# A change to a kernel

A Trainium2 kernel in Tile for eight cores. Each change is traced through the code before it is run; then its result is given, and at the end why.

## The inputs

From the reference program:

~~~python
kernel_name = 'mk_xattn_ffn_d1_seqx_r8_882644'
~~~

The reference program's inputs, by name, type and shape, before any split over the cores:

~~~text
x: bfloat16 [1, 1024, 128]
ctx_768: bfloat16 [1, 6404, 96]
L0_xattn_q_w: bfloat16 [128, 128]
L0_xattn_q_b: bfloat16 [128]
L0_xattn_k_w: bfloat16 [96, 128]
L0_xattn_k_b: bfloat16 [128]
L0_xattn_v_w: bfloat16 [96, 128]
L0_xattn_v_b: bfloat16 [128]
L0_xattn_ln_g: bfloat16 [128]
L0_xattn_ln_b: bfloat16 [128]
L0_xattn_tln_g: bfloat16 [96]
L0_xattn_tln_b: bfloat16 [96]
L0_ffn_norm_w: bfloat16 [128]
L0_ffn_w1: bfloat16 [512, 128]
L0_ffn_w3: bfloat16 [512, 128]
L0_ffn_w2: bfloat16 [128, 512]
L0_ffn_gate_w: bfloat16 [8, 128]
L0_ffn_a1: bfloat16 [8, 16, 128]
L0_ffn_b1: bfloat16 [8, 512, 16]
L0_ffn_a3: bfloat16 [8, 16, 128]
L0_ffn_b3: bfloat16 [8, 512, 16]
L0_ffn_a2: bfloat16 [8, 16, 512]
L0_ffn_b2: bfloat16 [8, 128, 16]
~~~

## The kernel

This version passes the check below.

~~~python
import contextlib
import struct
import concourse.bass as bass
import concourse.tile as tile
from concourse import mybir
F32 = mybir.dt.float32
BF16 = mybir.dt.bfloat16
F16 = mybir.dt.float16
I32 = mybir.dt.int32
ALU = mybir.AluOpType
ACTF = mybir.ActivationFunctionType
PSUM = bass.MemoryType.PSUM
H, DH, D, L, T, E = 16, 8, 128, 96, 128, 8
NT = 50
NL = 10
NO = 5
KW, VW = NO * 128, NO * 144
LOCAL = [(0, 2), (2, 6), (6, 10)]
SHIFT = -16.0
WARM0 = 6
WARM1 = 6
NLAST = 16
LO, HI = 1e-30, 1e25
SH2 = struct.unpack("<f", struct.pack("<I", 0xB800B800))[0]
ONE2 = struct.unpack("<f", struct.pack("<I", 0x3C003C00))[0]
def input_shard_spec():
    ranks = ("core_a", "core_b", "hbm")
    spec = {"x": (None, ranks, None)}
    for nm in ("a1", "b1", "a3", "b3", "a2", "b2"):
        spec["L0_ffn_" + nm] = (ranks, None, None)
    return spec
def kernel(tc, ins, outs):
    with contextlib.ExitStack() as st:
        _body(tc, ins, outs, st)
def _body(tc, ins, outs, st):
    nc = tc.nc
    x, ctx = ins["x"], ins["ctx_768"]
    out = outs[0]
    cpool = st.enter_context(tc.tile_pool(name="const", bufs=1))
    wpool = st.enter_context(tc.tile_pool(name="work", bufs=3))
    ppool = st.enter_context(tc.tile_pool(name="probs", bufs=4))
    def ct(shape, dt, name):
        return cpool.tile(shape, dt, name=name)
    def mm(o, lhsT, rhs, start=True, stop=True, **kw):
        return nc.tensor.matmul(o, lhsT, rhs, start=start, stop=stop, **kw)
    def ts(o, i, s1, s2, op0, op1=None):
        if op1 is None:
            return nc.vector.tensor_scalar(out=o, in0=i, scalar1=s1, scalar2=None, op0=op0)
        return nc.vector.tensor_scalar(out=o, in0=i, scalar1=s1, scalar2=s2, op0=op0, op1=op1)
    st.enter_context(tc.manual_schedule())
    x_sb = ct([T, D], BF16, "x_sb")
    ctx_sb = ct([128, NL, L], BF16, "ctx_sb")
    own_sb = ct([128, NO, L], BF16, "own_sb")
    ctx_v = ctx[0, 0:NL * 128].rearrange("(p j) l -> p j l", p=128)
    rows = ct([1, 6, 128], BF16, "rows")
    wq = ct([D, D], BF16, "wq")
    wk = ct([L, D], BF16, "wk")
    wv = ct([L, D], BF16, "wv")
    def row(eng, i, nm, n):
        eng.dma_start(out=rows[:, i, 0:n], in_=ins[nm][:].unsqueeze(0))
    nc.sync.dma_start(out=x_sb[:], in_=x[0])
    nc.scalar.dma_start(out=ctx_sb[:, 0:6], in_=ctx_v[:, 0:6])
    row(nc.sync, 0, "L0_xattn_ln_g", 128)
    row(nc.scalar, 1, "L0_xattn_ln_b", 128)
    nc.sync.dma_start(out=wk[:], in_=ins["L0_xattn_k_w"][:, :])
    nc.sync.dma_start(out=wq[:], in_=ins["L0_xattn_q_w"][:, :])
    nc.sync.dma_start(out=wv[:], in_=ins["L0_xattn_v_w"][:, :])
    pid = nc.sync.partition_id()
    nc.sync.dma_start(out=own_sb[:], in_=ctx[0, bass.ds(pid * (NO * 128) + NL * 128, NO * 128)].rearrange("(p j) l -> p j l", p=128))
    nc.sync.dma_start(out=ctx_sb[:, 6:10], in_=ctx_v[:, 6:10])
    row(nc.sync, 5, "L0_ffn_norm_w", 128)
    vb_row = ct([1, D], BF16, "vb_row")
    nc.sync.dma_start(out=vb_row[:], in_=ins["L0_xattn_v_b"][:].unsqueeze(0))
    c4 = ct([4, L], BF16, "c4")
    nc.sync.dma_start(out=c4[:], in_=ctx[0, 6400:6404])
    w1 = ct([128, 4, D], BF16, "w1")
    w3 = ct([128, 4, D], BF16, "w3")
    w2 = ct([D, 512], BF16, "w2")
    gw = ct([8, D], BF16, "gw")
    a1 = ct([16, D], BF16, "a1")
    a3 = ct([16, D], BF16, "a3")
    a2 = ct([16, 512], BF16, "a2")
    b1 = ct([128, 4, 16], BF16, "b1")
    b3 = ct([128, 4, 16], BF16, "b3")
    b2 = ct([128, 16], BF16, "b2")
    nc.sync.dma_start(out=w1[:], in_=ins["L0_ffn_w1"][:, :].rearrange("(a p) d -> p a d", p=128))
    nc.sync.dma_start(out=a1[:], in_=ins["L0_ffn_a1"][0])
    nc.sync.dma_start(out=b1[:], in_=ins["L0_ffn_b1"][0].rearrange("(a p) r -> p a r", p=128))
    nc.sync.dma_start(out=gw[:], in_=ins["L0_ffn_gate_w"][:, :])
    nc.sync.dma_start(out=w3[:], in_=ins["L0_ffn_w3"][:, :].rearrange("(a p) d -> p a d", p=128))
    nc.sync.dma_start(out=a3[:], in_=ins["L0_ffn_a3"][0])
    nc.sync.dma_start(out=b3[:], in_=ins["L0_ffn_b3"][0].rearrange("(a p) r -> p a r", p=128))
    nc.sync.dma_start(out=w2[:], in_=ins["L0_ffn_w2"][:, :])
    nc.sync.dma_start(out=a2[:], in_=ins["L0_ffn_a2"][0])
    nc.sync.dma_start(out=b2[:], in_=ins["L0_ffn_b2"][0])
    col = ct([128, 128], F32, "col")
    rowf = ct([128, 1], F32, "rowf")
    rowi = ct([128, 1], I32, "rowi")
    mhalf = ct([128, 8], F32, "mhalf")
    eps2 = ct([128, 1], F32, "eps2")
    ones = ct([128, 128], BF16, "ones")
    zer = ct([128, 512], BF16, "zer")
    warm = ct([128, 1], F32, "warm")
    cT = ct([128, NL, 128], F16, "cT")
    vA = ct([128, NL, H, DH + 1], F16, "vA")
    cTo = ct([128, NO, 128], F16, "cTo")
    vAo = ct([128, NO, H, DH + 1], F16, "vAo")
    cTa = ct([128, 8, KW], F16, "cTa")
    vAa = ct([128, 8, VW], F16, "vAa")
    U = [ct([128, 512], F16, "U%d" % i) for i in range(4)]
    nc.gpsimd.iota(rowf[:], pattern=[[0, 1]], base=0, channel_multiplier=1, allow_small_or_imprecise_dtypes=True)
    nc.gpsimd.iota(col[:], pattern=[[1, 128]], base=0, channel_multiplier=0, allow_small_or_imprecise_dtypes=True)
    nc.gpsimd.iota(rowi[:], pattern=[[0, 1]], base=0, channel_multiplier=1)
    nc.gpsimd.memset(ones[:], 1.0)
    row(nc.gpsimd, 2, "L0_xattn_q_b", 128)
    row(nc.gpsimd, 3, "L0_xattn_tln_g", 96)
    row(nc.gpsimd, 4, "L0_xattn_tln_b", 96)
    nc.gpsimd.memset(mhalf[:], -0.5)
    nc.gpsimd.memset(eps2[:], 1e-11)
    nc.vector.memset(zer[:].bitcast(F32), 0.0)
    nc.vector.memset(warm[:], 0.0)
    nc.scalar.activation(warm[:], warm[:], ACTF.Exp)
    def kT(j):
        if j < NL:
            return cT[:, j]
        r, k = divmod(j - NL, NO)
        return cTa[:, r, k * 128:(k + 1) * 128]
    def vE(j, h):
        if j < NL:
            return vA[:, j, h]
        r, k = divmod(j - NL, NO)
        o = k * 144 + h * 9
        return vAa[:, r, o:o + 9]
    ident = ct([128, 128], BF16, "ident")
    identh = ct([128, 128], F16, "identh")
    ts(identh[:], col[:], rowf[:], None, ALU.is_equal)
    ts(ident[:], col[:], rowf[:], None, ALU.is_equal)
    sh = ct([128, 3], I32, "sh")
    ts(sh[:, 0:1], rowi[:], 3, 3, ALU.logical_shift_right, ALU.bitwise_and)
    ts(sh[:, 1:2], rowi[:], 4, None, ALU.logical_shift_right)
    ts(sh[:, 2:3], rowi[:], 3, None, ALU.logical_shift_right)
    shf = ct([128, 3], F32, "shf")
    nc.vector.tensor_copy(out=shf[:], in_=sh[:])
    mask4 = ct([128, 4], F32, "mask4")
    ts(mask4[:], col[:, 0:4], shf[:, 0:1], None, ALU.is_equal)
    s_st = contextlib.ExitStack()
    psA = s_st.enter_context(tc.tile_pool(name="psA", bufs=1, space=PSUM))
    up = contextlib.ExitStack()
    ps0 = up.enter_context(tc.tile_pool(name="ps0", bufs=1, space=PSUM))
    pools = {}
    def newS():
        return pools["S"].tile([128, 1536], F32, name="S")
    def newM():
        return pools["M"].tile([128, 512], F32, name="m")
    ACC = {}
    def new_acc(pool):
        ACC[0] = pool.tile([128, 512], F32, name="acc")
        mm(ACC[0][:, 0:144], zer[:, 0:128], zer[:, 0:144], start=True, stop=False, skip_group_check=True)
    new_acc(psA)
    def stats_dve(src, n, eps_mul, eps_add, tag):
        s6 = wpool.tile([128, 6], F32, name="s6" + tag)
        mv = wpool.tile([128, 2], F32, name="mv" + tag)
        ve = wpool.tile([128, 1], F32, name="ve" + tag)
        r = wpool.tile([128, 1], F32, name="r" + tag)
        nc.vector.bn_stats(out=s6[0:n], in_=src)
        nc.vector.bn_aggr(out=mv[0:n], in_=s6[0:n])
        nc.gpsimd.tensor_scalar(out=ve[0:n], in0=mv[0:n, 1:2], scalar1=eps_mul, scalar2=eps_add, op0=ALU.mult, op1=ALU.add)
        nc.gpsimd.tensor_tensor(out=r[0:n], in0=ve[0:n], in1=mhalf[0:n, 0:1], op=ALU.pow)
        return mv, r
    GST = {}
    PREP = {g: (ctx_sb[:, a:b], cT[:, a:b], vA[:, a:b], b - a) for g, (a, b) in enumerate(LOCAL)}
    PREP["own"] = (own_sb[:], cTo[:], vAo[:], NO)
    def g_stats(g, part=None):
        src, _, _, n = PREP[g]
        if part in (None, 0):
            s6 = wpool.tile([128, NO, 6], F32, name="s6g")
            mv = wpool.tile([128, NO, 2], F32, name="mvg")
            r = wpool.tile([128, NO], F32, name="rg")
            GST[g] = (mv, r, s6)
        mv, r, s6 = GST[g]
        for k in range(n) if part is None else (range(0, n // 2), range(n // 2, n), ())[part]:
            nc.vector.bn_stats(out=s6[:, k], in_=src[:, k])
        if part in (None, 2):
            ve = wpool.tile([128, NO], F32, name="veg")
            for k in range(n):
                nc.vector.bn_aggr(out=mv[:, k], in_=s6[:, k])
            nc.gpsimd.tensor_scalar(out=ve[:, 0:n], in0=mv[:, 0:n, 1], scalar1=1e-5, scalar2=None, op0=ALU.add)
            nc.gpsimd.tensor_tensor(out=r[:, 0:n], in0=ve[:, 0:n], in1=mhalf[:, 0:n], op=ALU.pow)
    def g_norm(g):
        src, _, _, n = PREP[g]
        mv, r, _ = GST[g]
        cn = wpool.tile([128, NO, L], F16, name="cn")
        for k in range(n):
            ts(cn[:, k], src[:, k], mv[:, k, 0:1], r[:, k:k + 1], ALU.subtract, ALU.mult)
        GST[g] = cn
    def g_T(g, p1=None):
        _, dst, _, n = PREP[g]
        cn = GST[g]
        act = p1 is not None
        p1 = p1 or newM()
        p1b = p1[:].bitcast(F16)
        for k in range(n):
            nc.tensor.transpose(p1b[0:L, k * 128:(k + 1) * 128], cn[:, k], identh[:])
        o, i = dst[0:L].rearrange("p j n -> p (j n)"), p1b[0:L, 0:n * 128]
        if act:
            nc.scalar.activation(o, i, ACTF.Identity, bias=cols[0:L, 4:5], scale=cols[0:L, 3:4])
        else:
            ts(o, i, cols[0:L, 3:4], cols[0:L, 4:5], ALU.mult, ALU.add)
    def g_V(g, a=0, b=None):
        _, cTg, dst, n = PREP[g]
        b = n if b is None else b
        p3 = newM()
        for k in range(a, b):
            mm(p3[:, (k - a) * 128:(k - a + 1) * 128], cTg[0:L, k], wv[:])
        nc.vector.tensor_copy(out=dst[:, a:b, :, 0:DH], in_=p3[:, 0:(b - a) * 128].rearrange("p (j h d) -> p j h d", j=b - a, h=H))
    mvx, rx = stats_dve(x_sb[:], 128, 1.0 + 1e-5, 1e-10, "x")
    g_stats(0)
    p0 = [ps0.tile([128, 512], F32, name="p0_%d" % i) for i in range(7)]
    pT, pG, pTT, pus = p0[0], p0[1], p0[2], p0[3:7]
    pcol = pTT[:, 500:508]
    pTh = pT[:].bitcast(F16)
    def fill(p, n, w=128):
        for k in range(n):
            mm(p[:, 0:w], zer[:, 0:128], zer[:, 0:w])
    fill(pus[0], WARM0, 512)
    fill(pus[0], 2)
    cols = ct([128, 6], F32, "cols")
    def pc(i, n):
        mm(pcol[0:n, i:i + 1], rows[:, i, 0:n], ones[0:1, 0:1])
    wkm = ct([128, 4, L], BF16, "wkm")
    xn = ct([T, D], F16, "xn")
    xnT = ct([D, T], F16, "xnT")
    qT = ct([128, 128], F16, "qT")
    isq = float(1.0 / (8.0 ** 0.5))
    wkp = pG[:].bitcast(BF16)[:, 512:512 + L]
    nc.tensor.transpose(wkp, wk[:], ident[0:L, 0:L])
    pc(0, 128)
    pc(1, 128)
    for j in range(4):
        nc.scalar.activation(wkm[:, j], wkp, ACTF.Copy, scale=mask4[:, j:j + 1])
    ts(xn[:], x_sb[:], mvx[:, 0:1], rx[:], ALU.subtract, ALU.mult)
    fill(pus[0], 1)
    nc.tensor.transpose(pTh[:, 0:128], xn[:], identh[:])
    nc.vector.tensor_copy(out=cols[:, 0:2], in_=pcol[:, 0:2])
    g_stats(1, 0)
    pc(2, 128)
    ts(xnT[:], pTh[:, 0:128], cols[:, 0:1], cols[:, 1:2], ALU.mult, ALU.add)
    ts(cols[:, 2:3], pcol[:, 2:3], isq, None, ALU.mult)
    fill(pus[0], 4)
    mm(pT[:, 128:256], wq[:], xnT[:])
    nc.scalar.activation(qT[:], pT[:, 128:256], ACTF.Identity, bias=cols[:, 2:3], scale=isq)
    pc(3, 96)
    pc(4, 96)
    g_norm(0)
    nc.vector.tensor_copy(out=cols[0:L, 3:5], in_=pcol[0:L, 3:5])
    for i in range(4):
        nc.gpsimd.memset(U[i][96:128].bitcast(F32), SH2)
    nc.gpsimd.memset(cT[96:128, 0:6].bitcast(F32), ONE2)
    fill(pus[0], 1)
    g_T(0, pTT)
    for j in range(4):
        for i in range(4):
            pu = pT if i == 0 and j >= 2 else pus[i]
            mm(pu[0:L, j * 128:(j + 1) * 128], wkm[32 * i:32 * i + 32, j], qT[32 * i:32 * i + 32])
    fill(pG, 7)
    g_stats(1, 1)
    g_stats(1, 2)
    nc.vector.tensor_copy(out=U[0][0:L, 0:256], in_=pus[0][0:L, 0:256])
    nc.scalar.copy(out=U[0][0:L, 256:512], in_=pT[0:L, 256:512])
    nc.vector.tensor_copy(out=U[1][0:L], in_=pus[1][0:L])
    nc.scalar.copy(out=U[2][0:L], in_=pus[2][0:L])
    nc.vector.tensor_copy(out=U[3][0:L], in_=pus[3][0:L])
    up.close()
    pools["S"] = s_st.enter_context(tc.tile_pool(name="psS", bufs=2, space=PSUM, reuse_waits="tile"))
    pools["M"] = s_st.enter_context(tc.tile_pool(name="psM", bufs=1, space=PSUM, reuse_waits="tile"))
    nc.gpsimd.memset(vA[:, :, :, DH:DH + 1], 1.0)
    nc.gpsimd.memset(cT[96:128, 6:NL].bitcast(F32), ONE2)
    nc.gpsimd.memset(cTo[96:128].bitcast(F32), ONE2)
    nc.gpsimd.memset(vAo[:, :, :, DH:DH + 1], 1.0)
    units = [(j, i) for j in range(NT - NLAST) for i in range(4)] + [(j, i) for i in range(4) for j in range(NT - NLAST, NT)]
    blocks = [units[0:1], units[1:2], units[2:3], units[3:5]] + [units[k:k + 3] for k in range(5, 200, 3)]
    PS = {}
    PR = {}
    def QK(b):
        ps = newS()
        for u, (j, i) in enumerate(blocks[b]):
            mm(ps[:, u * 512:(u + 1) * 512], kT(j), U[i][:])
        PS[b] = ps
    def EXP(b):
        n = len(blocks[b])
        pr = ppool.tile([128, 1536], BF16, name="pr")
        nc.scalar.activation(pr[:, 0:n * 512], PS[b][:, 0:n * 512], ACTF.Exp)
        PR[b] = pr
    def AV(b):
        pr = PR[b]
        for u, (j, i) in enumerate(blocks[b]):
            for hh in range(4):
                h = i * 4 + hh
                mm(ACC[0][:, h * 9:h * 9 + 9], pr[:, (u * 4 + hh) * 128:(u * 4 + hh + 1) * 128], vE(j, h), start=False, stop=False, skip_group_check=True)
    L4 = {}
    c4T = ct([128, 4], F16, "c4T")
    def l4a():
        L4["s"] = stats_dve(c4[:], 4, 1.0, 1e-5, "c4")
        m4s = wpool.tile([64, 1], I32, name="m4s")
        m4f = wpool.tile([64, 1], F32, name="m4f")
        m4 = wpool.tile([64, H], BF16, name="m4")
        maskh = wpool.tile([128, H], BF16, name="maskh")
        ts(m4s[:], rowi[0:64], 2, None, ALU.logical_shift_right)
        nc.vector.tensor_copy(out=m4f[:], in_=m4s[:])
        ts(m4[:], col[0:64, 0:16], m4f[:], None, ALU.is_equal)
        ts(maskh[:], col[:, 0:16], shf[:, 2:3], None, ALU.is_equal)
        L4["m4"], L4["maskh"] = m4, maskh
    def l4b():
        mv, r = L4["s"]
        cn = wpool.tile([4, L], F16, name="cn4")
        ts(cn[:], c4[:], mv[0:4, 0:1], r[0:4], ALU.subtract, ALU.mult)
        p1 = newM()
        p1b = p1[:].bitcast(F16)
        nc.tensor.transpose(p1b[0:L, 0:4], cn[:], identh[0:4, 0:4])
        nc.vector.memset(c4T[96:128], 1.0)
        ts(c4T[0:L], p1b[0:L, 0:4], cols[0:L, 3:4], cols[0:L, 4:5], ALU.mult, ALU.add)
        cr = wpool.tile([L, H, 4], F16, name="cr4")
        nc.vector.tensor_copy(out=cr[:], in_=c4T[0:L].unsqueeze(1).to_broadcast([L, H, 4]))
        L4["cr"] = cr
    def l4c():
        cr = L4["cr"][:].rearrange("p h n -> p (h n)")
        p = newM()
        mm(p[:, 0:64], wk[:], cr)
        mm(p[0:64, 128:256], cr, wv[:])
        k4 = wpool.tile([D, H, 4], F16, name="k4")
        nc.vector.tensor_tensor(out=k4[:], in0=p[:, 0:64].rearrange("p (h n) -> p h n", h=H), in1=L4["maskh"][:].unsqueeze(2).to_broadcast([128, H, 4]), op=ALU.mult)
        v4 = wpool.tile([64, H, 9], F16, name="v4")
        m4 = L4["m4"]
        nc.vector.tensor_tensor(out=v4[:, :, 0:8], in0=p[0:64, 128:256].rearrange("p (h d) -> p h d", h=H), in1=m4[:].unsqueeze(2).to_broadcast([64, H, 8]), op=ALU.mult)
        nc.vector.tensor_copy(out=v4[:, :, 8], in_=m4[:])
        L4["k4"], L4["v4"] = k4, v4
    shc = ct([128, 1], F32, "shc")
    def l4d():
        p = newM()
        mm(p[0:64, 0:128], L4["k4"][:].rearrange("p h n -> p (h n)"), qT[:])
        pr = wpool.tile([64, 128], BF16, name="pr4")
        nc.scalar.activation(pr[:], p[0:64, 0:128], ACTF.Exp, bias=shc[0:64])
        mm(ACC[0][:, 0:144], pr[:], L4["v4"][:].rearrange("p h d -> p (h d)"), start=False, stop=False, skip_group_check=True)
    wo = ct([128, 3, 512], BF16, "wo")
    wa = ct([128, 8, 3, 512], BF16, "wa")
    gT = ct([D, 8], F32, "gT")
    xb = ct([T, D], F32, "xb")
    identf = ct([128, 128], F32, "identf")
    bT = ct([16, 3, 512], BF16, "bT")
    def f_xb():
        nc.vector.tensor_copy(out=identf[:], in_=ident[:])
        p = newM()
        mm(p[:, 0:128], ones[0:1, 0:128], vb_row[:])
        nc.vector.tensor_add(out=xb[:], in0=p[:, 0:128], in1=x_sb[:])
    def f_gate():
        p = newM()
        pb = p[:].bitcast(BF16)
        mm(p[:, 256:257], rows[:, 5], ones[0:1, 0:1])
        nc.tensor.transpose(pb[:, 0:8], gw[:], ident[0:8, 0:8])
        nc.vector.tensor_copy(out=cols[:, 5:6], in_=p[:, 256:257])
        ts(gT[:], pb[:, 0:8], cols[:, 5:6], None, ALU.mult)
    def f_bT(i, b):
        def go():
            p = newM()
            pb = p[:].bitcast(BF16)
            for k in range(4):
                nc.tensor.transpose(pb[0:16, k * 128:(k + 1) * 128], b[:, k], ident[:])
            ts(bT[:, i], pb[0:16, 0:512], 2.0, None, ALU.mult)
        return go
    def f_b2T():
        p = newM()
        pb = p[:].bitcast(BF16)
        nc.tensor.transpose(pb[0:16, 0:128], b2[:], ident[:])
        ts(bT[:, 2, 0:128], pb[0:16, 0:128], 2.0, None, ALU.mult)
    def pieces(piece, evac):
        box = []
        def go(k):
            def run():
                if k == 0:
                    box.append(newM())
                piece(box[0], k)
                if k == 3:
                    evac(box[0])
            return run
        return [go(k) for k in range(4)]
    def f_W(i, w, a):
        def piece(p, k):
            o = p[:, k * 128:(k + 1) * 128]
            mm(o, a[:], bT[:, i, k * 128:(k + 1) * 128], start=True, stop=False)
            mm(o, w[:, k], ident[:], start=False, stop=True)
        return pieces(piece, lambda p: ts(wo[:, i], p[:], cols[:, 5:6], None, ALU.mult))
    def f_W2():
        def piece(p, k):
            o = p[:, k * 128:(k + 1) * 128]
            mm(o, a2[:, k * 128:(k + 1) * 128], bT[:, 2, 0:128], start=True, stop=False)
            mm(o, w2[:, k * 128:(k + 1) * 128], ident[:], start=False, stop=True)
        return pieces(piece, lambda p: nc.vector.tensor_copy(out=wo[:, 2], in_=p[:]))
    ranks = [list(range(8))]
    def share(dst, src):
        with tc.collective(replica_groups=ranks, shared_outs=[dst], sems=1) as cc:
            (recv,) = cc.sems
            inc = cc.remote_dma_broadcast_einops(dst, src, remote_sem=recv, repeat="R p f -> S p R f")
            cc.wait_inc(recv, inc, acquire=[dst])
    def f_share():
        share(wa[:].rearrange("p r i f -> p r (i f)"), wo[:].rearrange("p i f -> p (i f)"))
    rec = ct([128, H], F32, "rec")
    x2 = ct([T, D], F32, "x2")
    s6f = ct([T, 4, 6], F32, "s6f")
    xh = ct([T, D], F32, "xh")
    xhT = ct([D, T], BF16, "xhT")
    xhTf = ct([D, T], F32, "xhTf")
    mine = ct([T, D], BF16, "mine")
    flag = ct([1, 1], I32, "flag")
    every = ct([T, 8, D], BF16, "every")
    FLAG = {}
    f_st = contextlib.ExitStack()
    def normalise(g):
        a3 = ACC[0][:, 36 * g:36 * g + 36].rearrange("p (h d) -> p h d", h=4)
        rg = rec[:, 4 * g:4 * g + 4]
        xg = x2[:, 32 * g:32 * g + 32]
        nc.vector.reciprocal(out=rg, in_=a3[:, :, 8])
        nc.vector.tensor_tensor(out=xg.rearrange("p (h d) -> p h d", h=4), in0=a3[:, :, 0:8], in1=rg.unsqueeze(2).to_broadcast([128, 4, 8]), op=ALU.mult)
        nc.vector.tensor_add(out=xg, in0=xg, in1=xb[:, 32 * g:32 * g + 32])
        nc.vector.bn_stats(out=s6f[:, g], in_=xg)
    def finish(att, check=True):
        mv = wpool.tile([128, 2], F32, name="mvf")
        sd = wpool.tile([128, 1], F32, name="sdf")
        r2 = wpool.tile([128, 1], F32, name="rf")
        nc.vector.bn_aggr(out=mv[:], in_=s6f[:].rearrange("p g s -> p (g s)"))
        nc.scalar.activation(sd[:], mv[:, 1:2], ACTF.Sqrt, bias=eps2[:], scale=1.0 + 1e-6)
        nc.vector.reciprocal(out=r2[:], in_=sd[:])
        ts(xh[:], x2[:], mv[:, 0:1], r2[:], ALU.subtract, ALU.mult)
        nc.scalar.activation(warm[:], sd[:], ACTF.Silu)
        att.close()
        if check:
            FLAG["cc"] = f_st.enter_context(tc.collective(replica_groups=ranks, shared_outs=[every[:]], sems=1))
        ps = contextlib.ExitStack()
        psT = ps.enter_context(tc.tile_pool(name="psT", bufs=1, space=PSUM, reuse_waits="tile"))
        px = psT.tile([128, 512], F32, name="px")
        if check:
            for k in range(WARM1):
                mm(px[:], zer[:, 0:128], zer[:])
            g1 = wpool.tile([128, H], F32, name="g1")
            g2 = wpool.tile([128, H], F32, name="g2")
            good = wpool.tile([128, H], F32, name="good")
            nc.gpsimd.tensor_scalar(out=g1[:], in0=rec[:], scalar1=LO, scalar2=None, op0=ALU.is_ge)
            nc.gpsimd.tensor_scalar(out=g2[:], in0=rec[:], scalar1=HI, scalar2=None, op0=ALU.is_le)
            nc.gpsimd.tensor_tensor(out=good[:], in0=g1[:], in1=g2[:], op=ALU.mult)
            gs = wpool.tile([1, 1], F32, name="gs")
            nc.gpsimd.tensor_reduce(out=gs[:], in_=good[:], axis=mybir.AxisListType.XYZWC, op=ALU.add)
            nc.gpsimd.tensor_copy(out=flag[:], in_=gs[:])
        nc.tensor.transpose(px[:, 0:128], xh[:], identf[:])
        nc.vector.tensor_copy(out=xhT[:], in_=px[:, 0:128])
        nc.scalar.copy(out=xhTf[:], in_=px[:, 0:128])
        SG, P1, P3, AC, PO = {}, {}, {}, {}, {}
        def H1(e):
            ph = psT.tile([128, 512], F32, name="h1", bufs=2)
            for k in range(4):
                mm(ph[:, k * 128:(k + 1) * 128], wa[:, e, 0, k * 128:(k + 1) * 128], xhT[:])
            P1[e] = ph
            SG[e] = wpool.tile([128, 512], BF16, name="sg")
            AC[e] = wpool.tile([128, 512], BF16, name="ac")
        def H3(e):
            p3 = psT.tile([128, 512], F32, name="h3", bufs=3)
            for k in range(4):
                mm(p3[:, k * 128:(k + 1) * 128], wa[:, e, 1, k * 128:(k + 1) * 128], xhT[:])
            P3[e] = p3
        def SILU(e, a=0, b=512):
            nc.scalar.activation(SG[e][:, a:b], P1[e][:, a:b], ACTF.Silu)
        def MUL(e, a=0, b=512):
            nc.vector.tensor_tensor(out=AC[e][:, a:b], in0=SG[e][:, a:b], in1=P3[e][:, a:b], op=ALU.mult)
        def po(e):
            return PO[e][:, 0:128]
        def O(e, ks=range(4)):
            if ks[0] == 0:
                PO[e] = px if e % 3 == 2 else psT.tile([128, 512], F32, name="po", bufs=2)
            for k in ks:
                mm(po(e), AC[e][:, k * 128:(k + 1) * 128], wa[:, e, 2, k * 128:(k + 1) * 128], start=(k == 0), stop=(k == 3))
        def ADD(e):
            if e < 6:
                sc = wpool.tile([T, D], F32, name="sc")
                nc.scalar.activation(sc[:], po(e), ACTF.Copy, scale=wn[:, e:e + 1])
                nc.gpsimd.tensor_add(out=x2[:], in0=x2[:], in1=sc[:])
            else:
                o = x2 if e == 6 or not check else mine
                nc.vector.scalar_tensor_tensor(out=o[:], in0=po(e), scalar=wn[:, e:e + 1], in1=x2[:], op0=ALU.mult, op1=ALU.add)
                if o is x2 and e == 7:
                    nc.scalar.copy(out=mine[:], in_=x2[:])
        mx = wpool.tile([128, 8], F32, name="mx")
        nb = wpool.tile([128, 1], F32, name="nb")
        mk = wpool.tile([128, 8], F32, name="mk")
        th = wpool.tile([128, 8], F32, name="th")
        lg = wpool.tile([128, 8], F32, name="lg")
        wn = wpool.tile([128, 8], F32, name="wn")
        for e in range(8):
            H1(e)
            if e < 7:
                SILU(e)
            else:
                ADD(4)
                SILU(e, 0, 256)
                O(5)
                ADD(5)
                SILU(e, 256, 512)
            H3(e)
            if e == 0:
                mm(px[:, 128:136], xhTf[:], gT[:])
            if e == 0:
                nc.vector.max(out=mx[:], in_=px[:, 128:136])
                nc.vector.tensor_copy(out=lg[:], in_=px[:, 128:136])
                ts(nb[:], mx[:, 0:1], mx[:, 1:2], -0.5, ALU.add, ALU.mult)
            if e != 1 and e < 7:
                MUL(e)
            if e == 1:
                nc.scalar.activation(th[:], lg[:], ACTF.Tanh, bias=nb[:])
                ts(mk[:], lg[:], mx[:, 1:2], 0.5, ALU.is_ge, ALU.mult)
                nc.vector.scalar_tensor_tensor(out=wn[:], in0=th[:], scalar=1.0, in1=mk[:], op0=ALU.add, op1=ALU.mult)
                MUL(1)
            if 2 <= e < 7:
                O(e - 2)
            if 3 <= e < 7:
                ADD(e - 3)
        MUL(7, 0, 256)
        O(6)
        MUL(7, 256, 512)
        O(7, (0, 1))
        O(7, (2, 3))
        if check:
            FLAG[0] = nc.values_load(flag[:], min_val=0, max_val=T * H)
        ADD(6)
        ADD(7)
        ps.close()
    def redo():
        r_st = contextlib.ExitStack()
        psA = r_st.enter_context(tc.tile_pool(name="rA", bufs=1, space=PSUM))
        pools["S"] = r_st.enter_context(tc.tile_pool(name="rS", bufs=2, space=PSUM))
        pools["M"] = r_st.enter_context(tc.tile_pool(name="rM", bufs=1, space=PSUM))
        new_acc(psA)
        for i in range(4):
            nc.vector.memset(U[i][96:128], 0.0)
        pm = ct([128, H, 5], F32, "pm")
        for h in range(H):
            for g in range(5):
                ps = newS()
                js = range(g * 12, min(g * 12 + 12, NT))
                u = U[h // 4][:, (h % 4) * 128:(h % 4 + 1) * 128]
                for k, j in enumerate(js):
                    mm(ps[:, k * 128:(k + 1) * 128], u, kT(j))
                n = len(js) * 128
                if g == 4:
                    mm(ps[:, n:n + 4], u, c4T[:])
                    n += 4
                nc.vector.reduce_max(out=pm[:, h, g:g + 1], in_=ps[:, 0:n], axis=mybir.AxisListType.X)
        s32 = ct([128, H], F32, "s32")
        nc.vector.reduce_max(out=s32[:], in_=pm[:], axis=mybir.AxisListType.X)
        ts(s32[:], s32[:], -1.0 / 32.0, None, ALU.mult)
        for h in range(H):
            sb = wpool.tile([128, 128], F32, name="sb")
            nc.vector.tensor_copy(out=sb[:], in_=s32[:, h:h + 1].to_broadcast([128, 128]))
            p = newM()
            mm(p[:, 0:128], sb[:], identf[:])
            nc.vector.tensor_copy(out=U[h // 4][96:128, (h % 4) * 128:(h % 4 + 1) * 128], in_=p[96:128, 0:128])
        for b in range(len(blocks)):
            QK(b)
            EXP(b)
            AV(b)
        v4 = ct([4, H, 9], F16, "v4x")
        p = newM()
        mm(p[0:4, 0:128], c4T[0:L], wv[:])
        nc.vector.memset(v4[:, :, 8:9], 1.0)
        nc.vector.tensor_copy(out=v4[:, :, 0:8], in_=p[0:4, 0:128].rearrange("p (h d) -> p h d", h=H))
        for i in range(4):
            p = newM()
            mm(p[0:4, :], c4T[:], U[i][:])
            pr = ppool.tile([128, 1536], BF16, name="pr")
            nc.scalar.activation(pr[0:4, 0:512], p[0:4, :], ACTF.Exp)
            for hh in range(4):
                h = i * 4 + hh
                mm(ACC[0][:, h * 9:h * 9 + 9], pr[0:4, hh * 128:(hh + 1) * 128], v4[:, h], start=False, stop=False, skip_group_check=True)
        for g in range(4):
            normalise(g)
        finish(r_st, check=False)
    QK(0)
    EXP(0)
    QK(1)
    EXP(1)
    g_norm(1)
    g_V(0)
    nc.vector.memset(shc[:], SHIFT)
    kv = contextlib.ExitStack()
    kvc = kv.enter_context(tc.collective(replica_groups=ranks, shared_outs=[cTa[:], vAa[:]], sems=2))
    def sh_c():
        inc = kvc.remote_dma_broadcast_einops(cTa[:], cTo[:].rearrange("p j n -> p (j n)"), remote_sem=kvc.sems[0], repeat="R p f -> S p R f")
        kvc.wait_inc(kvc.sems[0], inc, acquire=[cTa[:]])
    def sh_v():
        inc = kvc.remote_dma_broadcast_einops(vAa[:], vAo[:].rearrange("p j h d -> p (j h d)"), remote_sem=kvc.sems[1], repeat="R p f -> S p R f")
        kvc.wait_inc(kvc.sems[1], inc, acquire=[vAa[:]])
        kv.close()
    NB = len(blocks)
    plan = [[] for _ in range(NB)]
    early = {
        1: [lambda: g_T(1), lambda: g_stats("own")],
        3: [lambda: g_V(1), lambda: g_stats(2)],
        4: [lambda: g_norm("own")],
        5: [lambda: g_norm(2)],
        6: [lambda: g_T("own"), sh_c],
        7: [lambda: g_T(2)],
        8: [lambda: g_V(2)],
        9: [lambda: g_V("own", 0, 4)],
        10: [lambda: g_V("own", 4, 5), sh_v],
    }
    for k, fs in early.items():
        plan[k] += fs
    late = [l4a, l4b, f_xb, f_gate, l4c, f_bT(0, b1), l4d, f_bT(1, b3), f_b2T]
    for i, w, a in ((0, w1, a1), (1, w3, a3)):
        late += f_W(i, w, a)
    late += f_W2() + [f_share]
    for k, f in enumerate(late):
        plan[14 + 2 * k].append(f)
    last = {}
    for g in range(4):
        blk = max(k for k, us in enumerate(blocks) for u in us if u[1] == g)
        last.setdefault(blk, []).append(g)
    for b in range(NB):
        if b + 2 < NB:
            QK(b + 2)
        for f in plan[b]:
            f()
        if b:
            AV(b - 1)
        if b + 2 == NB:
            pw = newM()
            for k in range(3):
                mm(pw[:], zer[:, 0:128], zer[:])
        if b + 2 < NB:
            EXP(b + 2)
        for g in last.get(b - 1, ()):
            normalise(g)
    AV(NB - 1)
    normalise(3)
    nc.scalar.activation(warm[:], warm[:], ACTF.Sqrt)
    finish(s_st)
    with tc.If(FLAG[0] != T * H):
        redo()
    cc = FLAG["cc"]
    (recv,) = cc.sems
    inc = cc.remote_dma_broadcast_einops(every[:], mine[:], remote_sem=recv, repeat="R (q s) f -> S (R q) s f", sizes={"s": 8})
    cc.wait_inc(recv, inc, acquire=[every[:]])
    f_st.close()
    nc.sync.dma_start(out=out[0].rearrange("(p s) d -> p s d", p=128), in_=every[:])
~~~

## The check

Each version is built for the chip and then run in the instruction-level simulator with its race detector on. The run must end, and the outputs must be finite and agree with the reference within bounds. A version can fail by a data race, a semaphore race, a deadlock, NaN or inf, wrong values, a read of memory that it has not written, or a refusal by the build. The simulator fills memory that was never written with NaN and refuses most reads of bytes that still belong to an earlier tile. Tile gives a tile its slot at its first write; tiles of one tag take their slots in the order in which the code first writes them, while other ready work may be reordered; a deadlock over slots is found when the kernel is built.

## Change 1, to the kernel above

~~~diff
--- before.py
+++ after.py
@@ -135,6 +135,9 @@
     identh = ct([128, 128], F16, "identh")
     ts(identh[:], col[:], rowf[:], None, ALU.is_equal)
     ts(ident[:], col[:], rowf[:], None, ALU.is_equal)
+    perm = ct([128, 128], BF16, "perm")
+    permh = ct([128, 128], F16, "permh")
+    ts(permh[:].rearrange("p (h q s) -> p h q s", h=2, s=4), col[:].rearrange("p (q h s) -> p h q s", h=2, s=4), rowf[:], None, ALU.is_equal)
     sh = ct([128, 3], I32, "sh")
     ts(sh[:, 0:1], rowi[:], 3, 3, ALU.logical_shift_right, ALU.bitwise_and)
     ts(sh[:, 1:2], rowi[:], 4, None, ALU.logical_shift_right)
@@ -218,7 +221,6 @@
     p0 = [ps0.tile([128, 512], F32, name="p0_%d" % i) for i in range(7)]
     pT, pG, pTT, pus = p0[0], p0[1], p0[2], p0[3:7]
     pcol = pTT[:, 500:508]
-    pTh = pT[:].bitcast(F16)
     def fill(p, n, w=128):
         for k in range(n):
             mm(p[:, 0:w], zer[:, 0:128], zer[:, 0:w])
@@ -240,11 +242,11 @@
         nc.scalar.activation(wkm[:, j], wkp, ACTF.Copy, scale=mask4[:, j:j + 1])
     ts(xn[:], x_sb[:], mvx[:, 0:1], rx[:], ALU.subtract, ALU.mult)
     fill(pus[0], 1)
-    nc.tensor.transpose(pTh[:, 0:128], xn[:], identh[:])
+    mm(pT[:, 0:128], xn[:], permh[:])
     nc.vector.tensor_copy(out=cols[:, 0:2], in_=pcol[:, 0:2])
     g_stats(1, 0)
     pc(2, 128)
-    ts(xnT[:], pTh[:, 0:128], cols[:, 0:1], cols[:, 1:2], ALU.mult, ALU.add)
+    ts(xnT[:], pT[:, 0:128], cols[:, 0:1], cols[:, 1:2], ALU.mult, ALU.add)
     ts(cols[:, 2:3], pcol[:, 2:3], isq, None, ALU.mult)
     fill(pus[0], 4)
     mm(pT[:, 128:256], wq[:], xnT[:])
@@ -350,8 +352,10 @@
     def f_xb():
         nc.vector.tensor_copy(out=identf[:], in_=ident[:])
         p = newM()
-        mm(p[:, 0:128], ones[0:1, 0:128], vb_row[:])
-        nc.vector.tensor_add(out=xb[:], in0=p[:, 0:128], in1=x_sb[:])
+        nc.vector.tensor_copy(out=perm[:], in_=permh[:])
+        mm(p[:, 0:128], ones[0:1, 0:128], vb_row[:], start=True, stop=False)
+        mm(p[:, 0:128], perm[:], x_sb[:], start=False, stop=True)
+        nc.vector.tensor_copy(out=xb[:], in_=p[:, 0:128])
     def f_gate():
         p = newM()
         pb = p[:].bitcast(BF16)
@@ -433,7 +437,7 @@
         nc.scalar.activation(warm[:], sd[:], ACTF.Silu)
         att.close()
         if check:
-            FLAG["cc"] = f_st.enter_context(tc.collective(replica_groups=ranks, shared_outs=[every[:]], sems=1))
+            FLAG["cc"] = f_st.enter_context(tc.collective(replica_groups=ranks, shared_outs=[every[:]], sems=2))
         ps = contextlib.ExitStack()
         psT = ps.enter_context(tc.tile_pool(name="psT", bufs=1, space=PSUM, reuse_waits="tile"))
         px = psT.tile([128, 512], F32, name="px")
@@ -643,8 +647,10 @@
     with tc.If(FLAG[0] != T * H):
         redo()
     cc = FLAG["cc"]
-    (recv,) = cc.sems
-    inc = cc.remote_dma_broadcast_einops(every[:], mine[:], remote_sem=recv, repeat="R (q s) f -> S (R q) s f", sizes={"s": 8})
-    cc.wait_inc(recv, inc, acquire=[every[:]])
+    incs = [cc.remote_dma_broadcast_einops(every[:, 4 * h:4 * h + 4], mine[64 * h:64 * h + 64], remote_sem=cc.sems[h], repeat="R (q s) f -> S (R q) s f", sizes={"s": 4}) for h in range(2)]
+    for h in range(2):
+        cc.wait_inc(cc.sems[h], incs[h], acquire=[every[:, 4 * h:4 * h + 4]])
     f_st.close()
-    nc.sync.dma_start(out=out[0].rearrange("(p s) d -> p s d", p=128), in_=every[:])
+    out_v = out[0].rearrange("(p s) d -> p s d", p=128)
+    for h in range(2):
+        (nc.sync, nc.scalar)[h].dma_start(out=out_v[:, 4 * h:4 * h + 4], in_=every[:, 4 * h:4 * h + 4])
~~~

### Trace

1. The diff, hunk by hunk.
 - Setup: new const tiles `perm` (BF16, 256 B per partition) and `permh` (F16, 256 B). One VectorE `is_equal` writes `permh` through a regrouped view of itself and of `col`.
 - The `pTh` view of `pT` is removed.
 - Query path: the transpose of `xn` becomes `mm(pT[:, 0:128], xn[:], permh[:])`, and `xnT` reads fp32 `pT[:, 0:128]`.
 - `f_xb`: a copy into `perm`, a two-matmul group in one `m` tile, and a plain copy out to `xb`.
 - `finish`: the last collective takes `sems=2`.
 - Tail: two broadcasts into `every[:, 0:4]` and `every[:, 4:8]` from `mine[0:64]` and `mine[64:128]`, two waits, and two output DMAs on sync and scalar.

2. What `permh` holds. The output view is "p (h q s)" with h=2, s=4, so q=16 and the free index is n = 64h + 4q + s. The input view "p (q h s)" gives `col` = 8q + 4h + s. So permh[t, n] = 1 exactly where t = 8q + 4h + s.
 First: n=0 is token 0; n=3 is token 3; n=4 (q=1) is token 8. Middle: n=64 (h=1, q=0) is token 4. Last: n=127 (h=1, q=15, s=3) is 120+4+3 = 127. All 128 columns are written and the map is a bijection.

3. Legality of that instruction. Both views have shape [128, 2, 16, 4]: the partition and three free dims. The `col` steps are 4, 8, 1 fp32 elements, and all later steps stay inside the partition's row, as the Trainium skill requires of every dim after dim 0. Its 4-D tensor layout for an operand has room for three free dims. `rowf` is a [128,1] F32 scalar, as in the two lines above. `col` and `rowf` come from the GpSimd iotas issued earlier; Tile tracks these. Legal.

4. The new matmul. `matmul` gives lhsT.T @ rhs: out[d, n] = sum over t of xn[t, d]·permh[t, n] = xn[token(n), d]. Both operands are F16 with K=128. Each sum has one non-zero term, so fp32 PSUM holds the F16 value exactly. The old transpose gave xn[n, d]; only the column order differs. The per-row mean and `rx` were applied before the permutation, with tokens still in their own partitions, so the normalisation is right.

5. Does the wider fp32 region of `pT` clash? The old F16 result took fp32 columns 0:64; the new one takes 0:128. The next writer is `mm(pT[:, 128:256], wq[:], xnT[:])`, disjoint, and it reads `xnT`, so it follows the read of columns 0:128. The later `pu = pT` writes use 256:512. Every `start=True` clears bits of the bank, not data, and none of these groups accumulates across another. `pcol` lies in `pTT`, another bank. No use of `pTh` survives: its two uses were the two replaced lines.

6. Where does the row order spread? `qT` columns are now n. `U` comes from `qT`, so the score columns, the partitions of `ACC` and the rows of `rec` and `x2` all follow n. `l4d` uses `qT` too. Keys and values (`cT`, `vA`, `cTa`, `vAa`, `c4T`) do not involve `x`. `normalise` adds `xb`, which must therefore be in order n as well.

7. `f_xb`. The second matmul gives sum over t of perm[t, n]·x_sb[t, d] = x_sb[token(n), d], in order n. The first adds `vb_row` to every row. `start=True, stop=False` then `start=False, stop=True` is one accumulation group: the first matmul sets the bits over all 128 partitions and 128 columns, the second adds. Both matmuls take BF16 operands.
 Could K=1 followed by K=128 count as different row tiles colliding in one bank? The second starts at row 0 and spans the whole array; the first sits at row 0. The warning in the Trainium skill concerns different row tiles of one tiling mode running at once, and matmuls start and complete in program order. These two share row group 0, so they are not disjoint concurrent tiles.
 `perm` is written by the VectorE copy from `permh` just before its only reader; 0 and 1 survive F16 to BF16. `xb` is F32 in SBUF, copied from PSUM with a single PSUM input. `f_xb` is at plan[18], long before `normalise`.

8. Other users of token order. The gate, FFN and `finish` work per row of `x2`; `xh` is transposed with `identf`, keeping n. The flag is a sum over all rows and does not depend on order. `redo` reuses `U`, `xb` and the same `ACC` layout, so it also writes `mine` in order n. No line returns to `x_sb` row by row after `xb`.

9. The tail mapping. For h, source `mine[64h:64h+64]` has row 4q + s with s=4, q=16; destination partition R·16+q (8·16 = 128) and slot 4h+s. The source row 64h+4q+s holds token 8q+4h+s. Output view "(p s) d" with s=8 puts every[p, c] in row 8p+c = 128R + 8q + 4h + s, which is core R's token 8q+4h+s. For R=7, h=1, q=15, s=3: partition 127, slot 7, row 1023. Correct at the end, and for R=0, h=1, q=0, s=0: slot 4, row 4, token 4. Correct.

10. Semaphores of the tail. Before, one semaphore was unpacked by `(recv,) = cc.sems`; that line is gone, so the two-element list does not break it. Each broadcast has its own `cc.sems[h]` and its own `incs[h]`, so can one half's increments satisfy the other's wait? No: `wait_inc(cc.sems[h], incs[h], ...)` pairs them by h. The Trainium skill asks for one semaphore per transfer in flight, and this keeps to it. The two destinations are disjoint slots 0:4 and 4:8, and both waits come after both issues, so no core withholds a send while waiting for a peer. Together the halves cover the declared `shared_outs=[every[:]]`.

11. Source ordering and bounds. Both broadcasts read `mine`, whose writers are `ADD(7)` or the copy in `redo`, earlier in the trace. Source partitions 64:128 stay in the tile. Whether the builder of broadcasts takes a slice of a declared output is not shown; the slice keeps partition dim 0 and contiguous runs of 4·128 elements, so nothing printed speaks against it.

12. Output DMAs. Sync writes slots 0:4 and scalar slots 4:8; in DRAM, the alternating 4-row blocks are disjoint, so no order between queues is needed. Each reads only the half its `acquire` names. HWDGE on both engines is allowed and these are plain copies without cast.

13. Weighing. No fault came out of the layout, PSUM or semaphore checks; 512 B of new SBUF is small. The riskiest new access is the second-half broadcast into `every[:, 4:8]`; its order closes on `cc.wait_inc(cc.sems[h], incs[h], acquire=[every[:, 4 * h:4 * h + 4]])`, and its values close on the `permh` map. What remains is the unseen acceptance of sliced destinations, a possible refusal. The forecast is a pass.

Verdict before the run: it passes the check (chance of passing: 88 in 100).

### Result

The version passed the check.

## Why change 1 passed

A near version read memory that it had not written, or went out of bounds:

~~~text
concourse.bass_interp.WorkerFailure: Worker process crashed during simulation: 1 (exit code 1), 2 (exit code 1), 3 (exit code 1), 4 (exit code 1), 5 (exit code 1), 6 (exit code 1), 7 (exit code 1)
Worker 1 raised ValueError: every_340: access pattern [[8192, 8], [1, 8192]] at element offset 0, with 2-byte elements, spans bytes [0, 16384) of each partition, counted from the tensor's first byte there, but the tensor's bytes there are [0, 2048). On trn2 a run past the end does not wrap into the next partition: it lands on whatever is allocated after the tensor in the same one. Keep the access inside the tensor, or allocate one tensor that covers the whole range
[cut]
~~~

From that version to this one (the hunks that bear on the fault; one other is left out):

~~~diff
--- before.py
+++ after.py
@@ -136,4 +136,7 @@
     ts(identh[:], col[:], rowf[:], None, ALU.is_equal)
     ts(ident[:], col[:], rowf[:], None, ALU.is_equal)
+    perm = ct([128, 128], BF16, "perm")
+    permh = ct([128, 128], F16, "permh")
+    ts(permh[:].rearrange("p (h q s) -> p h q s", h=2, s=4), col[:].rearrange("p (q h s) -> p h q s", h=2, s=4), rowf[:], None, ALU.is_equal)
     sh = ct([128, 3], I32, "sh")
     ts(sh[:, 0:1], rowi[:], 3, 3, ALU.logical_shift_right, ALU.bitwise_and)
@@ -241,9 +243,9 @@
     ts(xn[:], x_sb[:], mvx[:, 0:1], rx[:], ALU.subtract, ALU.mult)
     fill(pus[0], 1)
-    nc.tensor.transpose(pTh[:, 0:128], xn[:], identh[:])
+    mm(pT[:, 0:128], xn[:], permh[:])
     nc.vector.tensor_copy(out=cols[:, 0:2], in_=pcol[:, 0:2])
     g_stats(1, 0)
     pc(2, 128)
-    ts(xnT[:], pTh[:, 0:128], cols[:, 0:1], cols[:, 1:2], ALU.mult, ALU.add)
+    ts(xnT[:], pT[:, 0:128], cols[:, 0:1], cols[:, 1:2], ALU.mult, ALU.add)
     ts(cols[:, 2:3], pcol[:, 2:3], isq, None, ALU.mult)
     fill(pus[0], 4)
@@ -351,6 +353,8 @@
         nc.vector.tensor_copy(out=identf[:], in_=ident[:])
         p = newM()
-        mm(p[:, 0:128], ones[0:1, 0:128], vb_row[:])
-        nc.vector.tensor_add(out=xb[:], in0=p[:, 0:128], in1=x_sb[:])
+        nc.vector.tensor_copy(out=perm[:], in_=permh[:])
+        mm(p[:, 0:128], ones[0:1, 0:128], vb_row[:], start=True, stop=False)
+        mm(p[:, 0:128], perm[:], x_sb[:], start=False, stop=True)
+        nc.vector.tensor_copy(out=xb[:], in_=p[:, 0:128])
     def f_gate():
         p = newM()
@@ -644,10 +648,9 @@
         redo()
     cc = FLAG["cc"]
-    half = [slice(0, 64), slice(64, 128)]
-    incs = [cc.remote_dma_broadcast_einops(every[hs], mine[hs], remote_sem=cc.sems[h], repeat="R (q s) f -> S (R q) s f", sizes={"s": 8}) for h, hs in enumerate(half)]
-    out_v = out[0].rearrange("(r h q s) d -> h r q (s d)", r=8, h=2, s=8)
-    for h, hs in enumerate(half):
-        cc.wait_inc(cc.sems[h], incs[h], acquire=[every[hs]])
+    incs = [cc.remote_dma_broadcast_einops(every[:, 4 * h:4 * h + 4], mine[64 * h:64 * h + 64], remote_sem=cc.sems[h], repeat="R (q s) f -> S (R q) s f", sizes={"s": 4}) for h in range(2)]
+    for h in range(2):
+        cc.wait_inc(cc.sems[h], incs[h], acquire=[every[:, 4 * h:4 * h + 4]])
     f_st.close()
-    for h, hs in enumerate(half):
-        (nc.sync, nc.scalar)[h].dma_start(out=out_v[h], in_=every[hs].rearrange("(r q) s d -> r q (s d)", r=8))
+    out_v = out[0].rearrange("(p s) d -> p s d", p=128)
+    for h in range(2):
+        (nc.sync, nc.scalar)[h].dma_start(out=out_v[:, 4 * h:4 * h + 4], in_=every[:, 4 * h:4 * h + 4])
~~~

The version could most easily have broken in how the final exchange is cut in two. Here each half takes slots of every partition: `every[:, 4 * h:4 * h + 4]` from `mine[64 * h:64 * h + 64]`. With `sizes={"s": 4}`, 64 source rows become q=16 partitions of 4 slots, and eight ranks fill 8·16 = 128 partitions. The store then reads `every[:, 4 * h:4 * h + 4]` with partitions still in dim 0.

The near version cut by partition, and its store picked each rank's 8 partitions: `every[hs].rearrange("(r q) s d -> r q (s d)", r=8)`. That puts r in dim 0 with step 8192 elements (8 rows of 1024) and q into a later dim. The message shows just that: `[[8192, 8], [1, 8192]]`, spanning 16384 bytes where the tensor has 2048. The rule, in message and SBUF page alike, is that later dims run along the same partition.

Cutting by slot, with the output view "(p s) d", needs tokens 8q+4h+s in row 64h+4q+s. `permh` supplies that order to `qT`, and `mm(p[:, 0:128], perm[:], x_sb[:], start=False, stop=True)` gives the residual the same order. Each half has its own semaphore and count, and its store waits through `acquire=`.

The trace in hindsight. The forecast was right. Step 9 decided it, with step 12's disjoint stores; steps 2, 4, 6 and 7 close the row order. Step 10 is false in part: "so no core withholds a send while waiting for a peer" rests on the waits coming after both issues, but a default `cc.wait_inc` only declares a count and holds no engine; later accesses to the acquired buffer wait. The pairing by `h` stands. Recounts agree: 8·16 = 128 partitions, last row 1023, 512 B of new tiles. Step 11 rested on unseen builder behaviour for sliced destinations; the pass settles that doubt. Step 7's row-tile argument is settled only for the checker; on a chip it is not run.

To carry over. When an SBUF exchange buffer is split for separate stores, check that each half keeps partitions in dim 0 alone; if that needs a new row order, follow the permutation through every addend to the output view.
